# TensorEngine hand-over from the sine feed-forward to the second attention: scores of tile 0, the last second-layer products and the value-block transposes

A Trainium2 kernel in raw Bass, reviewed for correctness before it was run.

## The reference

~~~python
import numpy as np
import jax
import jax.numpy as jnp
def _softmax(x, axis=-1):
    return jax.nn.softmax(x, axis=axis)
def _gelu(x):
    return jax.nn.gelu(x, approximate=True)
def _silu(x):
    return jax.nn.silu(x)
def _sigmoid(x):
    return jax.nn.sigmoid(x)
def _layernorm(x, axis=-1, eps=1e-05):
    m = jnp.mean(x, axis=axis, keepdims=True)
    v = jnp.var(x, axis=axis, keepdims=True)
    return (x - m) / jnp.sqrt(v + eps)
def _scatter_add(tgt, idx, src, axis=0):
    return tgt.at[idx].add(src)
def _segment_sum(src, seg, n):
    return jax.ops.segment_sum(src, seg, n)
kernel_name = 'mk_xattn_ffn_d2_seqx_r4_8f4743'
def setup_inputs(seed: int=0):
    np.random.seed(seed)
    _w = jnp.asarray
    def _rec_inputs():
        import jax
        import jax.numpy as jnp
        _rk = jax.random.key(seed)
        x = -0.0002928 + 1 * jax.random.normal(jax.random.fold_in(_rk, 1), (4, 1024, 256), jnp.float32)
        _lenS = 1024 - jax.random.randint(jax.random.fold_in(_rk, 7), (4,), 0, max(1, 1024 // 4) + 1, jnp.int32)
        _lenS2 = 77 - jax.random.randint(jax.random.fold_in(_rk, 8), (4,), 0, max(1, 77 // 4) + 1, jnp.int32)
        _ctx_1024P = jax.random.normal(jax.random.fold_in(_rk, 11), (4, 16, 256), jnp.float32)
        _ctx_1024c = jax.random.dirichlet(jax.random.fold_in(_rk, 511), 0.3 * jnp.ones((16,), jnp.float32), (4, 77))
        _ctx_1024t = jnp.einsum('bsk,bkd->bsd', _ctx_1024c, _ctx_1024P)
        _ctx_1024t = _ctx_1024t * jax.lax.rsqrt(jnp.mean(jnp.square(_ctx_1024t)) + 1e-12) * 0.953939
        ctx_1024 = 4.13588e-05 + 0.999923 * (_ctx_1024t + 0.3 * jax.random.normal(jax.random.fold_in(_rk, 611), (4, 77, 256), jnp.float32))
        _validS = jnp.arange(1024)[None, :] < _lenS[:, None]
        _validS2 = jnp.arange(77)[None, :] < _lenS2[:, None]
        _causal = jnp.tril(jnp.ones((1024, 1024), dtype=bool))
        mask_BxSxS2_ik0 = jnp.where(jnp.broadcast_to(_validS2[:, None, :], (4, 1024, 77)), 0, 1).astype(jnp.int32)
        return (x, ctx_1024, mask_BxSxS2_ik0)
    x, ctx_1024, mask_BxSxS2_ik0 = _rec_inputs()
    def _L0_xattn_setup():
        import jax, jax.numpy as jnp
        import numpy as np
        HIDDEN = 256
        NUM_HEADS = 16
        HEAD_DIM = HIDDEN // NUM_HEADS
        SCALE = 1.0 / float(np.sqrt(HEAD_DIM))
        key = jax.random.key(seed)
        ks = jax.random.split(key, 10)
        B, SQ, SKV = (2, 512, 1024)
        init = 0.02
        return {'query_states': jax.random.normal(ks[0], (B, SQ, HIDDEN), dtype=jnp.float32), 'key_value_states': jax.random.normal(ks[1], (B, SKV, HIDDEN), dtype=jnp.float32), 'Wq': jax.random.normal(ks[2], (HIDDEN, HIDDEN), dtype=jnp.float32) * init, 'bq': jnp.zeros((HIDDEN,), dtype=jnp.float32), 'Wk': jax.random.normal(ks[3], (HIDDEN, HIDDEN), dtype=jnp.float32) * init, 'bk': jnp.zeros((HIDDEN,), dtype=jnp.float32), 'Wv': jax.random.normal(ks[4], (HIDDEN, HIDDEN), dtype=jnp.float32) * init, 'bv': jnp.zeros((HIDDEN,), dtype=jnp.float32), 'Wo': jax.random.normal(ks[5], (HIDDEN, HIDDEN), dtype=jnp.float32) * init, 'bo': jnp.zeros((HIDDEN,), dtype=jnp.float32)}
    _L0_xattn_all = _L0_xattn_setup()
    _L0_xattn_in = {k: v for k, v in _L0_xattn_all.items() if k in ('Wq', 'bq', 'Wk', 'bk', 'Wv', 'bv', 'Wo', 'bo')}
    del _L0_xattn_all
    def _L0_ffn_setup():
        import jax, jax.numpy as jnp
        import numpy as np
        B, S, D_MODEL, D_FF = (4, 512, 256, 1024)
        def _quantum_transform(hidden, theta, w_real, w_imag):
            imag = w_imag * jnp.sin(theta + hidden * 0.1)
            quantum_phase = jnp.cos(theta) * w_real + jnp.sin(theta) * w_imag
            return hidden + quantum_phase * imag * 0.1
        key = jax.random.key(seed)
        ks = jax.random.split(key, 8)
        return {'x': jax.random.normal(ks[0], (B, S, D_MODEL), dtype=jnp.float32), 'W1': jax.random.normal(ks[1], (D_MODEL, D_FF), dtype=jnp.float32) * (1.0 / np.sqrt(D_MODEL)), 'b1': jnp.zeros((D_FF,), dtype=jnp.float32), 'quantum_phases': jax.random.normal(ks[2], (D_FF,), dtype=jnp.float32) * (2.0 * np.pi), 'quantum_weights_real': jax.random.normal(ks[3], (D_FF,), dtype=jnp.float32) * 0.1, 'quantum_weights_imag': jax.random.normal(ks[4], (D_FF,), dtype=jnp.float32) * 0.1, 'W2': jax.random.normal(ks[5], (D_FF, D_MODEL), dtype=jnp.float32) * (1.0 / np.sqrt(D_FF)), 'b2': jnp.zeros((D_MODEL,), dtype=jnp.float32)}
    _L0_ffn_all = _L0_ffn_setup()
    _L0_ffn_in = {k: v for k, v in _L0_ffn_all.items() if k in ('W1', 'b1', 'quantum_phases', 'quantum_weights_real', 'quantum_weights_imag', 'W2', 'b2')}
    del _L0_ffn_all
    def _L1_xattn_setup():
        import jax, jax.numpy as jnp
        import numpy as np
        B, NKV, NQ, D, H = (4, 512, 256, 256, 16)
        HD = D // H
        key = jax.random.key(seed)
        ks = jax.random.split(key, 9)
        s = 0.02
        return {'x': jax.random.normal(ks[0], (B, NKV, D), jnp.float32), 'y': jax.random.normal(ks[1], (B, NQ, D), jnp.float32), 'mask': jax.random.randint(ks[2], (B, NQ, NKV), 0, 2, jnp.int32), 'W_kv': jax.random.normal(ks[3], (D, 2 * D), jnp.float32) * s, 'b_kv': jnp.zeros((2 * D,), jnp.float32), 'W_q': jax.random.normal(ks[4], (D, D), jnp.float32) * s, 'b_q': jnp.zeros((D,), jnp.float32), 'W_o': jax.random.normal(ks[5], (D, D), jnp.float32) * s, 'b_o': jnp.zeros((D,), jnp.float32)}
    _L1_xattn_all = _L1_xattn_setup()
    _L1_xattn_in = {k: v for k, v in _L1_xattn_all.items() if k in ('W_kv', 'b_kv', 'W_q', 'b_q', 'W_o', 'b_o')}
    del _L1_xattn_all
    def _L1_ffn_setup():
        import jax, jax.numpy as jnp
        import numpy as np
        BLOCK = 16
        _GRID = jnp.array([0.0, 0.5, 1.0, 1.5, 2.0, 3.0, 4.0, 6.0], dtype=jnp.float32)
        _MID = jnp.array([0.25, 0.75, 1.25, 1.75, 2.5, 3.5, 5.0], dtype=jnp.float32)
        def fp4_quant_dequant(x):
            shape = x.shape
            xb = x.reshape(shape[:-1] + (shape[-1] // BLOCK, BLOCK))
            scale = jnp.max(jnp.abs(xb), axis=-1, keepdims=True) / 6.0
            scale = jnp.maximum(scale, jnp.float32(1e-12))
            xn = xb / scale
            idx = jnp.searchsorted(_MID, jnp.abs(xn))
            q = _GRID[idx] * jnp.sign(xn) * scale
            return q.reshape(shape)
        def fp4_linear(x, w):
            xq = fp4_quant_dequant(x)
            wq = fp4_quant_dequant(w)
            return jnp.einsum('bsk,nk->bsn', xq, wq)
        key = jax.random.key(seed)
        k1, k2, k3, k4 = jax.random.split(key, 4)
        H, I = (256, 704)
        x = jax.random.normal(k1, (4, 1024, H), dtype=jnp.float32)
        w_gate = jax.random.normal(k2, (I, H), dtype=jnp.float32) * 0.02
        w_up = jax.random.normal(k3, (I, H), dtype=jnp.float32) * 0.02
        w_down = jax.random.normal(k4, (H, I), dtype=jnp.float32) * 0.02
        return {'x': x, 'w_gate': w_gate, 'w_up': w_up, 'w_down': w_down}
    _L1_ffn_all = _L1_ffn_setup()
    _L1_ffn_in = {k: v for k, v in _L1_ffn_all.items() if k in ('w_gate', 'w_up', 'w_down')}
    del _L1_ffn_all
    return {'x': x, 'ctx_1024': ctx_1024, 'mask_BxSxS2_ik0': mask_BxSxS2_ik0, 'L0_xattn_Wq': _L0_xattn_in['Wq'], 'L0_xattn_bq': _L0_xattn_in['bq'], 'L0_xattn_Wk': _L0_xattn_in['Wk'], 'L0_xattn_bk': _L0_xattn_in['bk'], 'L0_xattn_Wv': _L0_xattn_in['Wv'], 'L0_xattn_bv': _L0_xattn_in['bv'], 'L0_xattn_Wo': _L0_xattn_in['Wo'], 'L0_xattn_bo': _L0_xattn_in['bo'], 'L0_ffn_W1': _L0_ffn_in['W1'], 'L0_ffn_b1': _L0_ffn_in['b1'], 'L0_ffn_quantum_phases': _L0_ffn_in['quantum_phases'], 'L0_ffn_quantum_weights_real': _L0_ffn_in['quantum_weights_real'], 'L0_ffn_quantum_weights_imag': _L0_ffn_in['quantum_weights_imag'], 'L0_ffn_W2': _L0_ffn_in['W2'], 'L0_ffn_b2': _L0_ffn_in['b2'], 'L1_xattn_W_kv': _L1_xattn_in['W_kv'], 'L1_xattn_b_kv': _L1_xattn_in['b_kv'], 'L1_xattn_W_q': _L1_xattn_in['W_q'], 'L1_xattn_b_q': _L1_xattn_in['b_q'], 'L1_xattn_W_o': _L1_xattn_in['W_o'], 'L1_xattn_b_o': _L1_xattn_in['b_o'], 'L1_ffn_w_gate': _L1_ffn_in['w_gate'], 'L1_ffn_w_up': _L1_ffn_in['w_up'], 'L1_ffn_w_down': _L1_ffn_in['w_down']}
def reference(x, ctx_1024, mask_BxSxS2_ik0, L0_xattn_Wq, L0_xattn_bq, L0_xattn_Wk, L0_xattn_bk, L0_xattn_Wv, L0_xattn_bv, L0_xattn_Wo, L0_xattn_bo, L0_ffn_W1, L0_ffn_b1, L0_ffn_quantum_phases, L0_ffn_quantum_weights_real, L0_ffn_quantum_weights_imag, L0_ffn_W2, L0_ffn_b2, L1_xattn_W_kv, L1_xattn_b_kv, L1_xattn_W_q, L1_xattn_b_q, L1_xattn_W_o, L1_xattn_b_o, L1_ffn_w_gate, L1_ffn_w_up, L1_ffn_w_down):
    import jax
    import jax.numpy as jnp
    def _L0_xattn_ref(query_states, key_value_states, Wq, bq, Wk, bk, Wv, bv, Wo, bo):
        import jax, jax.numpy as jnp
        import numpy as np
        HIDDEN = 256
        NUM_HEADS = 16
        HEAD_DIM = HIDDEN // NUM_HEADS
        SCALE = 1.0 / float(np.sqrt(HEAD_DIM))
        B, SQ, _ = query_states.shape
        _, SKV, _ = key_value_states.shape
        q = query_states @ Wq.T + bq
        k = key_value_states @ Wk.T + bk
        v = key_value_states @ Wv.T + bv
        q = q.reshape(B, SQ, NUM_HEADS, HEAD_DIM).transpose(0, 2, 1, 3) * SCALE
        k = k.reshape(B, SKV, NUM_HEADS, HEAD_DIM).transpose(0, 2, 1, 3)
        v = v.reshape(B, SKV, NUM_HEADS, HEAD_DIM).transpose(0, 2, 1, 3)
        scores = jnp.einsum('bhqd,bhkd->bhqk', q, k)
        attn = jax.nn.softmax(scores, axis=-1)
        ctx = jnp.einsum('bhqk,bhkd->bhqd', attn, v)
        ctx = ctx.transpose(0, 2, 1, 3).reshape(B, SQ, HIDDEN)
        return ctx @ Wo.T + bo
    def _L0_ffn_ref(x, W1, b1, quantum_phases, quantum_weights_real, quantum_weights_imag, W2, b2):
        import jax, jax.numpy as jnp
        import numpy as np
        B, S, D_MODEL, D_FF = (4, 512, 256, 1024)
        def _quantum_transform(hidden, theta, w_real, w_imag):
            imag = w_imag * jnp.sin(theta + hidden * 0.1)
            quantum_phase = jnp.cos(theta) * w_real + jnp.sin(theta) * w_imag
            return hidden + quantum_phase * imag * 0.1
        hidden = jnp.einsum('bsd,df->bsf', x, W1) + b1
        q = _quantum_transform(hidden, quantum_phases, quantum_weights_real, quantum_weights_imag)
        act = jax.nn.relu(q)
        return jnp.einsum('bsf,fd->bsd', act, W2) + b2
    def _L1_xattn_ref(x, y, mask, W_kv, b_kv, W_q, b_q, W_o, b_o):
        import jax, jax.numpy as jnp
        import numpy as np
        B, NKV, NQ, D, H = (4, 512, 256, 256, 16)
        HD = D // H
        b, nkv, _ = x.shape
        nq = y.shape[1]
        kv = x @ W_kv + b_kv
        q = y @ W_q + b_q
        kv = kv.reshape(b, nkv, H, 2 * HD).transpose(0, 2, 1, 3)
        q = q.reshape(b, nq, H, HD).transpose(0, 2, 1, 3)
        k, v = (kv[..., :HD], kv[..., HD:])
        scores = jnp.einsum('bhqd,bhkd->bhqk', q, k) / jnp.sqrt(jnp.float32(HD))
        scores = jnp.where(mask[:, None, :, :] == 0, jnp.float32(-1e+20), scores)
        attn = jax.nn.softmax(scores, axis=-1)
        vals = jnp.einsum('bhqk,bhkd->bhqd', attn, v)
        vals = vals.transpose(0, 2, 1, 3).reshape(b, nq, D)
        return vals @ W_o + b_o
    def _L1_ffn_ref(x, w_gate, w_up, w_down):
        import jax, jax.numpy as jnp
        import numpy as np
        BLOCK = 16
        _GRID = jnp.array([0.0, 0.5, 1.0, 1.5, 2.0, 3.0, 4.0, 6.0], dtype=jnp.float32)
        _MID = jnp.array([0.25, 0.75, 1.25, 1.75, 2.5, 3.5, 5.0], dtype=jnp.float32)
        def fp4_quant_dequant(x):
            shape = x.shape
            xb = x.reshape(shape[:-1] + (shape[-1] // BLOCK, BLOCK))
            scale = jnp.max(jnp.abs(xb), axis=-1, keepdims=True) / 6.0
            scale = jnp.maximum(scale, jnp.float32(1e-12))
            xn = xb / scale
            idx = jnp.searchsorted(_MID, jnp.abs(xn))
            q = _GRID[idx] * jnp.sign(xn) * scale
            return q.reshape(shape)
        def fp4_linear(x, w):
            xq = fp4_quant_dequant(x)
            wq = fp4_quant_dequant(w)
            return jnp.einsum('bsk,nk->bsn', xq, wq)
        gate = fp4_linear(x, w_gate)
        y = fp4_linear(x, w_up)
        h = jax.nn.silu(gate) * y
        return fp4_linear(h, w_down)
    x = x + _L0_xattn_ref(_layernorm(x, axis=-1), ctx_1024, L0_xattn_Wq, L0_xattn_bq, L0_xattn_Wk, L0_xattn_bk, L0_xattn_Wv, L0_xattn_bv, L0_xattn_Wo, L0_xattn_bo)
    x = x + _L0_ffn_ref(_layernorm(x, axis=-1), L0_ffn_W1, L0_ffn_b1, L0_ffn_quantum_phases, L0_ffn_quantum_weights_real, L0_ffn_quantum_weights_imag, L0_ffn_W2, L0_ffn_b2)
    x = x + _L1_xattn_ref(ctx_1024, _layernorm(x, axis=-1), mask_BxSxS2_ik0, L1_xattn_W_kv, L1_xattn_b_kv, L1_xattn_W_q, L1_xattn_b_q, L1_xattn_W_o, L1_xattn_b_o)
    x = x + _L1_ffn_ref(_layernorm(x, axis=-1), L1_ffn_w_gate, L1_ffn_w_up, L1_ffn_w_down)
    return x
_drawn_inputs = setup_inputs
def setup_inputs(seed=0):
    import zlib
    import numpy as np
    out = dict(_drawn_inputs(seed))
    spreads = {'L0_xattn_bq': (0.0, 0.8),
     'L0_xattn_bk': (0.0, 2.0),
     'L0_xattn_bv': (0.0, 0.1),
     'L0_xattn_bo': (0.0, 0.1),
     'L0_ffn_b1': (0.0, 0.1),
     'L0_ffn_b2': (0.0, 0.1),
     'L1_xattn_b_kv': (0.0, 0.314),
     'L1_xattn_b_q': (0.0, 2.0),
     'L1_xattn_b_o': (0.0, 0.1)}
    factors = {'L0_xattn_Wq': 8.0,
     'L0_xattn_Wk': 8.0,
     'L0_ffn_quantum_phases': 8.0,
     'L0_ffn_quantum_weights_real': 35.628,
     'L0_ffn_quantum_weights_imag': 8.0,
     'L1_xattn_W_q': 21.365}
    for name, (base, spread) in spreads.items():
        noise = np.random.default_rng([zlib.crc32(name.encode()), seed]).standard_normal(out[name].shape)
        drawn = base * np.exp(spread * noise) if base else spread * noise
        out[name] = jnp.asarray(drawn.astype(out[name].dtype))
    for name, factor in factors.items():
        out[name] = (out[name] * factor).astype(out[name].dtype)
    return out
~~~

## The kernel before

This version passed the check below.

Parts that the change does not touch are left out, as marked.

~~~python
from collections import namedtuple
from contextlib import ExitStack
import concourse.bass as bass
from concourse import mybir
P = 128
ALU = mybir.AluOpType
ACT = mybir.ActivationFunctionType
AX = mybir.AxisListType
F32 = mybir.dt.float32
BF16 = mybir.dt.bfloat16
I32 = mybir.dt.int32
F32R = mybir.dt.float32r
B, S, D, KV = 4, 1024, 256, 77
H, HD = 16, 16
FF0, FF1 = 1024, 704
KC = D // P
R = S // P
T = B * R
HK = H * KV
NCH = -(-HK // P)
HKP = NCH * P
CH = [c * P // KV for c in range(NCH)]
NJ = 3
VW = HD + 1
QB = 16
V_SLOTS = [(c, h, max(CH[c], 8 * h), min(CH[c] + NJ, 8 * h + 8)) for c in range(NCH) for h in range(KC)
           if CH[c] < 8 * h + 8 and CH[c] + NJ > 8 * h]
NF1 = -(-FF1 // P)
ROWS = 32
NB = P // ROWS
PAIR = ROWS // HD
BH = KC * PAIR
EXP_GROUPS = [(0, 4), (4, 8), (8, 10)]
MAGIC = 1.5 * 2.0 ** 23
TWO_PI = 6.283185307179586
PI_IN = 3.1415925
TURNS = 0.1 / TWO_PI
MASKED = -1e20
ATT_FIRST, ATT_LOOP_FROM, ATT_LOOP_TO = -3, 5, T - 3
G = 4
NG = T // G
NF = FF0 // P
AHEAD = 3
GU_COLS = 2 * NF1 * D
W4_COLS = GU_COLS + KC * NF1 * P
W4_PIECES = ATT_LOOP_TO - ATT_LOOP_FROM
PIECE = W4_COLS // W4_PIECES
PB = PIECE // QB
# ... lines 49 to 75 left out
def in_banks(nc, prefix, plan):
    with ExitStack() as stack:
        return {name: stack.enter_context(nc.psum_tensor(f"{prefix}_{name}", [P, 512 * n], F32)) for name, n in plan}
def build(nc, x_in, ctx_in, mask_in, att0_in, att1_in, w1_in, w2_in, w4_in, cols_in, rows_in,
          blockmask_in, headmask_in, ident_in, out):
    with ExitStack() as ctx:
        def sb(name, shape, dt=F32):
            return ctx.enter_context(nc.sbuf_tensor(name, shape, dt))
        def sem(name):
            return ctx.enter_context(nc.semaphore(name))
# ... lines 86 to 125 left out
        tiles_s = placed(nc, "s", base, [
            ("xTs", [P, 2, 2, KC, G * P], F32R, 10624), ("turn", [P, 4, G * P], I32, 27008),
            ("arg", [P, 2, G * P], F32, 35200), ("pre", [P, 2, G * P], F32, 39296),
            ("sine", [P, 2, G * P], F32, 43392), ("hid", [P, 4, 2, G * P], F32R, 47488),
            ("full", [P, 2, G * P], F32, 63872), ("st", [P, G, 6], F32, 67968), ("mv", [P, G, 2], F32, 68064),
            ("rstd", [P, G, 1], F32, 68096)])
# ... lines 132 to 150 left out
        att0 = Attention(nc, sem, 0, g, tiles0, in_banks(nc, "a0", [
            ("psS0", 1), ("psS1", 1), ("psS2", 1), ("psS3", 1), ("psQ", 1), ("psT", 1), ("psO", 1), ("psY", 1)]))
        sine = Sine(nc, sem, g, tiles_s, in_banks(nc, "s", [
            ("psX0", 1), ("psX1", 1), ("psH0", 1), ("psH1", 1), ("psH2", 1), ("psH3", 1), ("psY0", 1), ("psY1", 1)]))
        att1 = Attention(nc, sem, 1, g, tiles1, in_banks(nc, "a1", [
            ("psQ", 1), ("psY", 1), ("psS0", 1), ("psS1", 1), ("psS2", 1), ("psS3", 1), ("psT", 1), ("psO", 1)]))
        fp4 = Fp4(nc, sem, g, tiles_f, in_banks(nc, "f", [("psB", 1), ("psY", 1), ("psGU", 3), ("psM", 2), ("psA", 1)]))
        with nc.Block() as block:
            @block.sync
            def _(sp):
                inputs.loads(sp)
                sp.wait_ge(w_split, 4)
                sp.dma_start(w4[:], w4_in).then_inc(in_w4, 16)
                sp.wait_ge(sine.h_mm, NF * NG)
                for b in range(B):
                    sp.dma_start(att1.mask[:, b * R * KV:(b + 1) * R * KV],
# ... lines 167 to 169 left out
            def _(dve):
                a, s = att0.vector(dve), sine.vector(dve)
                a.pads()
                inputs.angles(dve)
# ... lines 174 to 232 left out
                a.sums(1, 1)
                a.moments(1)
                s.eighth(NG - 1, 4)
                a.sums(2, 0)
                a.normalise(1, 1)
                a.moments(0)
                s.eighth(NG - 1, 5)
                s.eighth(NG - 1, 6)
                a.query_low(0, 0)
                att1.keys.bias_row(dve)
                a.pads()
                s.eighth(NG - 1, 7)
                a.masks(0)
                a.step_scores(0, 0)
                s.residual(NG - 1)
                a.step_input(0, 0)
                att1.keys.values(dve)
                f4.begin()
                for i in range(1, T):
                    a.step_scores(i, i % 2)
                    a.step_input(i, i % 2)
                    if i == 1:
                        att1.keys.projection_low(dve)
                    if 0 < i < B:
                        a.masks(i)
                    if i - T - 2 >= fp4.FIRST:
                        f4.step(i - T - 2)
                a.outputs(T - 2, 0)
                f4.pads()
                for n in range(2):
                    f4.weight_low(n)
                a.output_low(T - 2, 0)
                a.residual(T - 2)
                for n in range(2, fp4.LOWS):
                    f4.weight_low(n)
                f4.step(-2)
                a.outputs(T - 1, 1)
                f4.step(-1)
                a.output_low(T - 1, 1)
                a.residual(T - 1)
                for i in range(0, fp4.LAST):
                    f4.step(i)
            @block.gpsimd
            def _(pool):
                a, s = att0.gpsimd(pool), sine.gpsimd(pool)
                inputs.fill(pool)
                for i in range(ATT_FIRST, T):
                    a.step(i, i % 2)
                    if i >= T - G:
                        s.deviation(i - (T - G))
                s.add_bias(0)
                s.add_bias(1)
                s.deviation(G)
                s.add_bias(2)
                s.add_bias(3)
                for q in range(1, G):
                    s.deviation(G + q)
                for n in range(NG - 1):
                    for f in range(NF):
                        s.eighth(n, f)
                a, f4 = att1.gpsimd(pool), fp4.gpsimd(pool)
                for f in range(NF):
                    s.eighth(NG - 1, f)
                    if f in (0, 3, 4):
                        a.deviation((0, 3, 4).index(f), (0, 3, 4).index(f) % 2)
                a.add_bias(0)
                a.add_bias(1)
                for i in range(0, T + 2):
                    a.step(i, i % 2)
                    if i - T - 2 >= fp4.FIRST:
                        f4(i - T - 2)
                for i in range(0, fp4.LAST):
                    f4(i)
            @block.scalar
            def _(act):
                a, s = att0.scalar(act), sine.scalar(act)
                inputs.constants(act)
                inputs.sines(act)
                act.wait_ge(inputs.in_const, 16 * 4)
                att0.keys.key_copies(act)
                for i in range(ATT_FIRST, 0):
                    a.step(i, i % 2)
                att0.keys.value_copies(act)
                for i in range(0, T):
                    a.step(i, i % 2)
                    if i == 0:
                        att0.keys.projection_high(act)
                    if 0 < i < B:
                        att0.keys.later_keys(act, i)
                a.exponents(T - 1, 1, 0)
                s.input_high(0, 0)
                a.exponents(T - 1, 1, 1)
                s.input_high(0, 1)
                a.attended_high(T - 2, 0)
                a.exponents(T - 1, 1, 2)
                s.turns(0, 0)
                a.attended_high(T - 1, 1)
                s.turns(0, 1)
                s.sines(0, 0)
                s.turns(0, 2)
                for n in range(NG - 1):
                    for f in range(NF):
                        s.eighth(n, f)
                a, f4 = att1.scalar(act), fp4.scalar(act)
                s.eighth(NG - 1, 0)
                att1.keys.key_copies(act)
                s.eighth(NG - 1, 1)
                s.eighth(NG - 1, 2)
                s.eighth(NG - 1, 3)
                att1.keys.value_copy(act, 0)
                a.input_copy(0, 0)
                s.eighth(NG - 1, 4)
                s.eighth(NG - 1, 5)
                att1.keys.value_copy(act, 1)
                a.query_high(0, 0)
                s.eighth(NG - 1, 6)
                s.eighth(NG - 1, 7)
                for i in range(0, T):
                    a.step(i, i % 2)
                    if i == 0:
                        att1.keys.projection_high(act)
                    if 0 < i < B:
                        att1.keys.later_keys(act, i)
                    if i - T - 2 >= fp4.FIRST:
                        f4.step(i - T - 2)
                a.exponents(T - 1, 1, 0)
                for n in range(2):
                    f4.weight_copy(n)
                a.exponents(T - 1, 1, 1)
                a.attended_high(T - 2, 0)
                for n in range(2, 4):
                    f4.weight_copy(n)
                a.exponents(T - 1, 1, 2)
                for n in range(4, fp4.LOWS):
                    f4.weight_copy(n)
                f4.step(-2)
                for n in range(fp4.LOWS, len(fp4.groups)):
                    f4.weight_copy(n)
                a.attended_high(T - 1, 1)
                f4.step(-1)
                for i in range(0, fp4.LAST):
                    f4.step(i)
            @block.tensor
            def _(pe):
                a, s = att0.tensor(pe), sine.tensor(pe)
                pe.wait_ge(inputs.in_ctx, 16)
                pe.wait_ge(inputs.in_wk, 16)
                att0.keys.key_products(pe)
                pe.wait_ge(inputs.in_cols, 16)
                pe.wait_ge(inputs.in_const, 16 * 4)
                pe.wait_ge(inputs.in_w0, 32)
                for h in range(KC):
                    att0.keys.value_product(pe, h)
                att0.keys.bias_product(pe)
                a.input_transposes(0, 0)
                a.queries(0, 0)
                for i in range(0, T):
                    a.scores(i, i % 2)
                    a.step_rest(i, i % 2)
                    if i == 0:
                        att0.keys.value_transposes(pe)
                a.prob_transposes(T - 1, 1, 0)
                s.input_transposes(0, 0)
                a.prob_transposes(T - 1, 1, 1)
                s.input_transposes(0, 1)
                a.attended(T - 2, 0)
                a.prob_transposes(T - 1, 1, 2)
                a.projected(T - 2, 0)
                a.weighted_values(T - 1, 1)
                s.first_layer(0, 0)
                a.attended(T - 1, 1)
                s.first_layer(0, 1)
                a.projected(T - 1, 1)
                s.first_layer(0, 2)
                s.eighth(0, 0)
                pe.wait_ge(att0.x_done, T)
                for n in range(NG - 1):
                    for f in range(1 if n == 0 else 0, NF):
                        s.eighth(n, f)
                a, f4 = att1.tensor(pe), fp4.tensor(pe)
                s.eighth(NG - 1, 0)
                pe.wait_ge(in_w1, 16)
                att1.keys.key_products(pe)
                s.eighth(NG - 1, 1)
                s.eighth(NG - 1, 2)
                att1.keys.value_product(pe, 0)
                s.eighth(NG - 1, 3)
                pe.wait_ge(att1.keys.k_low, KC + 1)
                a.input_transposes(0, 0)
                s.eighth(NG - 1, 4)
                att1.keys.value_product(pe, 1)
                s.eighth(NG - 1, 5)
                a.queries(0, 0)
                s.eighth(NG - 1, 6)
                att1.keys.bias_product(pe)
                s.eighth(NG - 1, 7)
                pe.wait_ge(sine.pre_ready, NF * NG)
                a.scores(0, 0)
                s.eighth(NG, 0)
                a.step_rest(0, 0)
                pe.wait_ge(sine.x_done, 2 * NG)
                att1.keys.value_transposes(pe)
                for i in range(1, T):
                    a.scores(i, i % 2)
                    a.step_rest(i, i % 2)
                a.prob_transposes(T - 1, 1, 0)
                f4.weight_transposes(0, 2)
                a.prob_transposes(T - 1, 1, 1)
                f4.weight_transposes(2, 4)
                a.attended(T - 2, 0)
                a.prob_transposes(T - 1, 1, 2)
                a.projected(T - 2, 0)
                f4.weight_transposes(4, fp4.LOWS)
                a.weighted_values(T - 1, 1)
                f4.weight_transposes(fp4.LOWS, len(fp4.groups))
                f4.step(-1)
                a.attended(T - 1, 1)
                f4.step(0)
                a.projected(T - 1, 1)
                for i in range(1, fp4.LAST):
                    f4.step(i)
class Keys:
    def __init__(self, nc, sem, g, l, kblk, wo, kTs, vT, psK, psVT, psV):
        self.nc, self.g, self.l, self.psK, self.psVT, self.psV = nc, g, l, psK, psVT, psV
        if l == 0:
            g["key_sems"] = [sem(f"b_{n}") for n in ("k_mm", "k_high", "k_low", "vT_mm", "vT_ready", "bias_mm",
                                                     "bias_done", "wo_high")]
        self.k_mm, self.k_high, self.k_low, self.vT_mm, self.vT_ready, self.bias_mm, self.bias_done, self.wo_high = (
            g["key_sems"])
        self.v_mm, self.vblk_done, self.first_keys, self.more_keys = (
            sem(f"b{l}_{n}") for n in ("v_mm", "vblk_done", "first_keys", "more_keys"))
        self.kblk, self.wo, self.kTs, self.vT = kblk, wo, kTs, vT
    def key_products(self, pe):
        nc, l, ctxT, wat = self.nc, self.l, self.g["ctxT"], self.g["wat"][self.l]
        for h in range(KC):
            for k in range(KC):
                mm = nc.tensor.matmul(self.psK[h][:, 0:B * KV], wat[:, k, D + h * P:D + (h + 1) * P], ctxT[:, k, :],
                                      start=(k == 0), stop=(k == KC - 1))
            mm.then_inc(self.k_mm, 1)
    def value_product(self, pe, h):
        nc, l, ctxT, wat = self.nc, self.l, self.g["ctxT"], self.g["wat"][self.l]
        if l and h == 0:
            pe.wait_ge(self.k_low, KC * l + KC)
        if l and h == 1:
            pe.wait_ge(self.vT_ready, KC * l + 1)
        for k in range(KC):
            mm = nc.tensor.matmul(self.psVT[h][:, 0:B * KV], wat[:, k, 3 * D + h * P:3 * D + (h + 1) * P],
                                  ctxT[:, k, :], start=(k == 0), stop=(k == KC - 1))
        mm.then_inc(self.vT_mm, 1)
    def bias_product(self, pe):
        nc, l, wat, cols = self.nc, self.l, self.g["wat"][self.l], self.g["cols"]
        if l:
            pe.wait_ge(self.vT_ready, KC * l + KC)
        for k in range(KC):
            mm = nc.tensor.matmul(self.psV[1][:, 0:D],
                                  cols[:, C_BV + 2 * l + k:C_BV + 2 * l + k + 1].broadcast_to([P, P]),
                                  wat[:, k, 2 * D:3 * D], start=(k == 0), stop=(k == KC - 1))
        mm.then_inc(self.bias_mm, 1)
    def value_transposes(self, pe):
        pe.wait_ge(self.vT_ready, KC * (self.l + 1))
        for n, (c, h, _, _) in enumerate(V_SLOTS):
            if n == 1:
                pe.wait_ge(self.bias_done, self.l + 1)
            if n >= 3:
                pe.wait_ge(self.vblk_done, n - 2)
            off = (c * P) % KV
            for b in range(B):
                mm = self.nc.tensor.transpose(self.psV[n % 3][:, b * P:(b + 1) * P], self.vT[:, h, b, off:off + P],
                                              self.g["ident"][:])
            mm.then_inc(self.v_mm, 1)
    def key_copies(self, act):
        bk = C_BK + 2 * self.l
        for h in range(KC):
            act.wait_ge(self.k_mm, KC * self.l + h + 1)
            self.nc.scalar.activation(self.kTs[:, 0, h, :], self.psK[h][:, 0:B * KV], ACT.Identity,
                                      bias=self.g["cols"][:, bk + h:bk + h + 1]).then_inc(self.k_high, 1)
    def value_copy(self, act, h):
        act.wait_ge(self.vT_mm, KC * self.l + h + 1)
        self.nc.scalar.copy(self.vT[:, h].rearrange("p b (r k) -> p b r k", r=3),
                            self.psVT[h][:, 0:B * KV].rearrange("p (b k) -> p b k", b=B).unsqueeze(2)
                            .broadcast_to([P, B, 3, KV])).then_inc(self.vT_ready, 1)
    def value_copies(self, act):
        for h in range(KC):
            self.value_copy(act, h)
    def projection_high(self, act):
        self.nc.scalar.copy(self.wo[:, 0], self.g["wat"][self.l][:, :, 2 * D:3 * D]).then_inc(self.wo_high, 1)
    def head_block(self, b, n):
        return (self.kblk[:, :, b, :, n * KV:(n + 1) * KV],
                self.kTs[:, :, :, b * KV:(b + 1) * KV].bitcast(F32), self.g["pairmask"][:, n:n + 1])
    def first_keys_on_vector(self, dve):
        dve.wait_ge(self.k_low, KC * (self.l + 1))
        for n in range(PAIR):
            dst, src, mask = self.head_block(0, n)
            self.nc.vector.tensor_scalar(dst, src, mask, None, ALU.mult).then_inc(self.first_keys, 1)
    def later_keys(self, act, b):
        if b == 1:
            act.wait_ge(self.k_low, KC * (self.l + 1))
            act.wait_ge(self.g["pairmask_set"], 1)
        for n in range(PAIR):
            dst, src, mask = self.head_block(b, n)
            self.nc.scalar.activation(dst, src, ACT.Copy, scale=mask).then_inc(self.more_keys, 1)
    def key_lows(self, dve):
        bk = C_BK + 2 * self.l
        for h in range(KC):
            dve.wait_ge(self.k_high, KC * self.l + h + 1)
            self.nc.vector.scalar_tensor_tensor(self.kTs[:, 1, h, :], self.psK[h][:, 0:B * KV],
                                                self.g["cols"][:, bk + h:bk + h + 1],
                                                self.kTs[:, 0, h, :].bitcast(F32), ALU.add, ALU.subtract
                                                ).then_inc(self.k_low, 1)
    def bias_row(self, dve):
        l, rows = self.l, self.g["rows"]
        dve.wait_ge(self.bias_mm, self.l + 1)
        self.nc.vector.tensor_tensor(rows[:, 2 * l, :], rows[:, 2 * l, :], self.psV[1][:, 0:D],
                                     ALU.add).then_inc(self.bias_done, 1)
    def projection_low(self, dve):
        l, g = self.l, self.g
        dve.wait_ge(self.wo_high, self.l + 1)
        self.nc.vector.tensor_tensor(self.wo[:, 1], g["wat"][l][:, :, 2 * D:3 * D], self.wo[:, 0].bitcast(F32),
                                     ALU.subtract)
    def values(self, dve):
        nc, l, g = self.nc, self.l, self.g
        vb = g["vblk"][:].rearrange("p b (n w) -> p b n w", w=VW)
        if l == 0:
            nc.vector.tensor_copy(vb[:, :, :, HD:VW],
                                  g["blockmask"][:, :].unsqueeze(1).unsqueeze(3).broadcast_to([P, B, NCH * NJ, 1]))
        for n, (c, h, h0, h1) in enumerate(V_SLOTS):
            dve.wait_ge(self.v_mm, n + 1)
            i0, width, col = c * NJ + h0 - CH[c], h1 - h0, (h0 - 8 * h) * HD
            nc.vector.tensor_tensor(
                vb[:, :, i0:i0 + width, 0:HD],
                self.psV[n % 3][:].rearrange("p (b n) -> p b n", b=B)[:, :, col:col + width * HD]
                .rearrange("p b (n w) -> p b n w", w=HD),
                g["blockmask"][:, i0:i0 + width].unsqueeze(1).unsqueeze(3).broadcast_to([P, B, width, HD]),
                ALU.mult).then_inc(self.vblk_done, 1)
class Inputs:
    def __init__(self, nc, sem, g):
        self.nc, self.g = nc, g
        self.in_cols, self.in_const, self.in_ctx, self.in_wk, self.in_w0, self.ang_link, self.ang_ready, self.sin_ready = (
            sem(n) for n in ("in_cols", "in_const", "in_ctx", "in_wk", "in_w0", "ang_link", "ang_ready", "sin_ready"))
        self.expo_set, g["pairmask_set"] = sem("expo_set"), sem("pairmask_set")
        self.ang = g["ang"]
        self.linked = 0
    def loads(self, sp):
        g, x, wat = self.g, self.g["x"], self.g["wat"]
        xv = g["x_in"].rearrange("b (p r) d -> b p r d", r=R)
        w0 = g["att0_in"].rearrange("(k p) n -> p k n", p=P)
        sp.dma_start(g["ctxT"][:], g["ctx_in"].rearrange("(k p) n -> p k n", p=P)).then_inc(self.in_ctx, 16)
        sp.dma_start(wat[0][:, :, D:2 * D], w0[:, :, D:2 * D]).then_inc(self.in_wk, 16)
        sp.dma_start(x[:, 0:2, :], xv[0][:, 0:2, :]).then_inc(g["in_xa"], 16)
        sp.dma_start(wat[0][:, :, 0:D], w0[:, :, 0:D]).then_inc(self.in_w0, 16)
        sp.dma_start(wat[0][:, :, 2 * D:4 * D], w0[:, :, 2 * D:4 * D]).then_inc(self.in_w0, 16)
        sp.dma_start(x[:, 2:R, :], xv[0][:, 2:R, :]).then_inc(g["in_x0"], 16)
        for b in range(1, B):
            sp.dma_start(x[:, b * R:(b + 1) * R, :], xv[b]).then_inc(g["in_x"], 16)
        for n, name in enumerate(("w1_in", "w2_in")):
            sp.dma_start(g["w4"][:, n * KC * FF0:(n + 1) * KC * FF0].rearrange("p (k n) -> p k n",
                                                                             n=g[name].shape[1]),
                         g[name].rearrange("(k p) n -> p k n", p=P)).then_inc(g["in_ffn"], 16)
        sp.dma_start(wat[1][:], g["att1_in"].rearrange("(k p) n -> p k n", p=P)).then_inc(g["in_w1"], 16)
    def constants(self, act):
        g = self.g
        act.dma_start(g["cols"][:], g["cols_in"]).then_inc(self.in_cols, 16)
        for dst, src in ((g["ident"], "ident_in"), (g["headmask"], "headmask_in"), (g["rows"], "rows_in"),
                         (g["blockmask"], "blockmask_in")):
            act.dma_start(dst[:], g[src]).then_inc(self.in_const, 16)
        act.wait_ge(self.in_cols, 16)
    def fill(self, pool):
        nc, g = self.nc, self.g
        nc.gpsimd.memset(g["expo"][:, 0:1], -0.5).then_inc(self.expo_set, 1)
        nc.gpsimd.memset(g["expo"][:, 1:2], 1e-5).then_inc(self.expo_set, 1)
        pool.wait_ge(self.expo_set, 2)
        pool.wait_ge(self.in_const, 16 * 4)
        nc.gpsimd.tensor_copy(g["identb"][:], g["ident"][:])
    def pair_mask(self, dve):
        dve.wait_ge(self.in_const, 16 * 4)
        self.nc.vector.tensor_reduce(self.g["pairmask"][:], self.g["headmask"][:].rearrange("p (j n) -> p n j", n=PAIR),
                                     AX.X, ALU.add).then_inc(self.g["pairmask_set"], 1)
    def sines(self, act):
        act.wait_ge(self.ang_ready, 1)
        self.nc.scalar.activation(self.ang[:, 3, :], self.ang[:, 2, :], ACT.Sin).then_inc(self.sin_ready, 1)
    def link(self, dve, ins):
        self.linked += 1
        ins.then_inc(self.ang_link, 1)
        dve.wait_ge(self.ang_link, self.linked)
    def less_turns(self, dve, a, k, parts):
        nc = self.nc
        self.link(dve, nc.vector.tensor_scalar(k, a, 1.0 / TWO_PI, MAGIC, ALU.mult, ALU.add))
        self.link(dve, nc.vector.tensor_scalar(k, k, MAGIC, None, ALU.subtract))
        for part in parts:
            self.link(dve, nc.vector.scalar_tensor_tensor(a, k, -part, a, ALU.mult, ALU.add))
    def angles(self, dve):
        nc, ang, cols, thb = self.nc, self.ang, self.g["cols"], self.g["thb"]
        sn, cs = ang[:, 0, 0:8], ang[:, 0, 8:16]
        dve.wait_ge(self.in_cols, 16)
        self.link(dve, nc.vector.tensor_copy(sn, cols[:, C_TH:C_TH + 8]))
        self.less_turns(dve, sn, ang[:, 1, 0:8], (6.28125, TWO_PI - 6.28125))
        self.link(dve, nc.vector.scalar_tensor_tensor(thb[:], cols[:, C_B1:C_B1 + 8], 0.1, sn, ALU.mult, ALU.add))
        self.link(dve, nc.vector.tensor_scalar(cs, sn, TWO_PI / 4, None, ALU.add))
        self.less_turns(dve, cs, ang[:, 1, 8:16], (TWO_PI,))
        nc.vector.tensor_scalar(ang[:, 2, :], ang[:, 0, :], PI_IN, -PI_IN, ALU.min, ALU.max).then_inc(self.ang_ready, 1)
    def coefficients(self, dve):
# ... lines 634 to 703 left out
class Attention:
    def __init__(self, nc, sem, l, g, sb, banks):
# ... lines 706 to 721 left out
        self.shifted_ready, self.prob_mm, self.prob_ready, self.pv_mm, self.rden_set, self.on_ready = (
            sm(n) for n in ("shifted_ready", "prob_mm", "prob_ready", "pv_mm", "rden_set", "on_ready"))
        self.oT_mm, self.oT_high, self.oT_low, self.y_mm, self.x_done = (
            sm(n) for n in ("oT_mm", "oT_high", "oT_low", "y_mm", "x_done"))
        if l:
            self.mb_set = sm("mb_set")
# ... lines 728 to 735 left out
    def vector(self, dve):
# ... lines 737 to 777 left out
        def residual(t):
            wait(dve, self.y_mm, t + 1)
            wait(dve, self.bias_added, t + 1)
            nc.vector.tensor_tensor(x[:, t, :], x[:, t, :], psY[:, 0:D], ALU.add).then_inc(self.x_done, 1)
        def sums(t, u):
            if l == 0 and t == 0:
# ... lines 784 to 911 left out
    def tensor(self, pe):
# ... lines 913 to 964 left out
        def attended(t, u):
            wait(pe, self.on_ready, t + 1)
            wait(pe, self.x_done, t)
            transpose_pair(psY, on[:, u, :], self.oT_mm)
        def prob_transposes(t, u, n):
# ... lines 970 to 1008 left out
class Sine:
    def __init__(self, nc, sem, g, sb, banks):
        self.nc, self.g = nc, g
        self.st, self.mv, self.rstd, self.xTs, self.turn, self.arg, self.pre, self.sine, self.hid, self.full = (
            sb[n] for n in ("st", "mv", "rstd", "xTs", "turn", "arg", "pre", "sine", "hid", "full"))
        old_w = g["wat"][0][:].rearrange("p k n -> p (k n)")
        self.xhat = [old_w[:, n:n + D] for n in (D, 2 * D, 3 * D, 5 * D)]
# ... lines 1016 to 1022 left out
        self.xT_mm, self.xT_high, self.xT_low, self.h_mm, self.turn_ready, self.arg_ready, self.sine_ready = (
            sm(n) for n in ("xT_mm", "xT_high", "xT_low", "h_mm", "turn_ready", "arg_ready", "sine_ready"))
        self.pre_ready, self.hid_full, self.hid_low, self.hid_used, self.x_done = (
            sm(n) for n in ("pre_ready", "hid_full", "hid_low", "hid_used", "x_done"))
    def vector(self, dve):
        nc, x, coef, thb = self.nc, self.g["x"], self.g["coef"], self.g["thb"]
        st, mv, rstd, xhat, xTs = self.st, self.mv, self.rstd, self.xhat, self.xTs
        psH, psY, psX = self.psH, self.psY, self.psX
        def residual(s):
            wait(dve, self.hid_used, NF * (s + 1))
            wait(dve, self.bias_added, G * (s + 1))
            for b in range(2):
                xs = x[:, s * G + 2 * b:s * G + 2 * b + 2, :]
                nc.vector.tensor_tensor(xs, xs, psY[b], ALU.add).then_inc(self.x_done, 1)
        def sums(t):
            nc.vector.bn_stats(st[:, t % G, :], x[:, t, :]).then_inc(self.st_set, 1)
# ... lines 1039 to 1057 left out
        def transformed(s, f):
            n = NF * s + f
            wait(dve, self.sine_ready, n + 1)
            wait(dve, self.hid_full, n - 1)
            nc.vector.scalar_tensor_tensor(self.pre[:, f % 2, :], self.sine[:, f % 2, :], coef[:, f:f + 1],
                                           psH[f % 4][:], ALU.mult, ALU.add).then_inc(self.pre_ready, 1)
        def eighth(s, f):
# ... lines 1065 to 1108 left out
    def scalar(self, act):
# ... lines 1110 to 1117 left out
        def sines(s, f):
            n = NF * s + f
            wait(act, self.arg_ready, n + 1)
            wait(act, self.pre_ready, n - 1)
            nc.scalar.activation(self.sine[:, f % 2, :], self.arg[:, f % 2, :], ACT.Sin, scale=2.0 * PI_IN
                                 ).then_inc(self.sine_ready, 1)
        def activations(s, f):
# ... lines 1125 to 1148 left out
    def tensor(self, pe):
        nc, ident, w1, w2 = self.nc, self.g["ident"], self.g["w1"], self.g["w2"]
        xhat, xTs, hid, psH, psY, psX = self.xhat, self.xTs, self.hid, self.psH, self.psY, self.psX
        PARTS = ((1, 0), (0, 1), (0, 0))
# ... lines 1153 to 1162 left out
        def second_layer(s, f):
            wait(pe, self.hid_low, NF * s + f + 1)
            for q in range(G):
                if f == 0 and q % 2 == 0:
                    wait(pe, self.x_done, 2 * (s - 1) + q // 2 + 1)
                for a, b in PARTS:
                    mm = nc.tensor.matmul(psY[q // 2][:, q % 2, :], hid[:, f % 4, a, q * P:(q + 1) * P], w2[:, b, f, :],
# ... lines 1170 to 1188 left out
NX, NH = D // QB, FF1 // QB
OUT_TILES = 4
SG = 4
KICK = 1.5 * 2.0 ** 22
SEGMENTS = ((0, 512), (512, 1024), (1024, 2 * FF1))
HTA = 4
# ... lines 1195 to 1198 left out
class Fp4:
    FIRST, LAST = -10, T + 3
    LOWS = 2 * 2 * KC
    def __init__(self, nc, sem, g, sb, banks):
# ... lines 1203 to 1220 left out
        self.xT_mm, self.xT_high, self.xT_low, self.gu_mm, self.silu_ready, self.hid_ready = (sm(n) for n in (
            "xT_mm", "xT_high", "xT_low", "gu_mm", "silu_ready", "hid_ready"))
        self.hT_mm, self.hT_copied, self.y_mm, self.x_done, self.stored = (sm(n) for n in ("hT_mm", "hT_copied", "y_mm", "x_done", "stored"))
        self.w_mm, self.w_copied, self.w_low = (sm(n) for n in ("w_mm", "w_copied", "w_low"))
        gu = w4[:, 0:GU_COLS].rearrange("p (m j k) -> p m j k", m=2, j=NF1)
# ... lines 1226 to 1237 left out
    def vector(self, dve):
# ... lines 1239 to 1247 left out
        (xres_ready, hinv_set, hval_ready, hexp_set, kick_ready, hround_set, hres_ready, xT_high) = (
            self.xres_ready, self.hinv_set, self.hval_ready, self.hexp_set, self.kick_ready, self.hround_set, self.hres_ready, self.xT_high)
        (xT_low, gu_mm, silu_ready, hid_ready, y_mm, x_done, w_copied, w_low) = (
            self.xT_low, self.gu_mm, self.silu_ready, self.hid_ready, self.y_mm, self.x_done, self.w_copied, self.w_low)
        const_set, kick, hres = self.const_set, self.kick, self.hres
        own = [0]
# ... lines 1254 to 1257 left out
        def residual(t):
            wait(dve, y_mm, t + 1)
            nc.vector.tensor_tensor(x[:, t, :], x[:, t, :], psY[:, 0:D], ALU.subtract).then_inc(x_done, 1)
        def x_powers(t, u):
            wait(dve, xval_ready, t + 1)
# ... lines 1263 to 1421 left out
    def scalar(self, act):
# ... lines 1423 to 1432 left out
        LOWER = 1.0 - 2.0 ** -22
# ... lines 1434 to 1487 left out
    def tensor(self, pe):
# ... lines 1489 to 1493 left out
        (const_set, xres_ready, hres_ready, xT_mm, xT_low, gu_mm, silu_ready, hid_ready) = (
            self.const_set, self.xres_ready, self.hres_ready, self.xT_mm, self.xT_low, self.gu_mm, self.silu_ready, self.hid_ready)
        hT_mm, hT_copied, y_mm, x_done = self.hT_mm, self.hT_copied, self.y_mm, self.x_done
        w_mm, w_copied, w_low = self.w_mm, self.w_copied, self.w_low
        TERMS = [(k, a, b) for k in range(KC) for a, b in ((1, 0), (0, 1), (0, 0))]
        def down_product(t, u, c0, c1):
            if c0 == 0:
                wait(pe, x_done, t)
                wait(pe, hT_copied, 2 * t + 1)
            for c in range(c0, c1):
# ... lines 1504 to 1566 left out
    def stores(self, sp):
        x, out, x_done, stored = self.g["x"], self.g["out"], self.x_done, self.stored
        for t, n in [(t, OUT_TILES) for t in range(0, T - OUT_TILES, OUT_TILES)] + [(T - 4, 2), (T - 2, 1), (T - 1, 1)]:
            b, r = t // R, t % R
            sp.wait_ge(x_done, t + n)
            sp.dma_start(out[b].rearrange("(p r) d -> p r d", r=R)[:, r:r + n, :], x[:, t:t + n, :]
                         ).then_inc(stored, 16)
        sp.wait_ge(stored, 16 * (T // OUT_TILES + 2))
def kernel(x, ctx_1024, mask_BxSxS2_ik0, L0_xattn_Wq, L0_xattn_bq, L0_xattn_Wk, L0_xattn_bk, L0_xattn_Wv, L0_xattn_bv,
# ... lines 1576 to 1617 left out
    for name, a in arrays.items():
        a = np.ascontiguousarray(a)
        feeds[f"in_{name}"] = a
        args.append(nc.dram_tensor(f"in_{name}", a.shape, mybir.dt.from_np(a.dtype), kind="ExternalInput").ap())
    args.append(nc.dram_tensor("out_x", (B, S, D), F32, kind="ExternalOutput").ap())
# ... lines 1623 to 1626 left out
~~~

## The change

The kernel runs two attention layers, a sine feed-forward and an fp4 feed-forward as hand-synchronised instruction streams, with each phase started inside the tail of the one before. This version shortens the TensorEngine stream where the sine phase gives way to the second attention. After tile 0's scores, the last sine products and the rest of tile 0's step, the engine goes straight into the value-block transposes. Those are paced by their own semaphores: `vT_ready`, `bias_done` and `vblk_done`.

~~~diff
--- before.py
+++ after.py
@@ -429,9 +429,8 @@
                 pe.wait_ge(sine.pre_ready, NF * NG)
                 a.scores(0, 0)
                 s.eighth(NG, 0)
                 a.step_rest(0, 0)
-                pe.wait_ge(sine.x_done, 2 * NG)
                 att1.keys.value_transposes(pe)
                 for i in range(1, T):
                     a.scores(i, i % 2)
                     a.step_rest(i, i % 2)
~~~

## The check

The check is the build for the chip, then a run in the instruction-level simulator with its race detector on. The run must end, and the outputs must be finite and agree with the reference within bounds. The ways it can end:

A. it passes
B. a data race: two accesses to the same memory (SBUF, PSUM or DRAM) that nothing orders, a PSUM bank conflict among them
C. a semaphore race: a wait that different increments can meet, or an increment or clear that is not ordered with a wait and can change what the wait sees
D. deadlock or hang: instructions wait on each other for ever, whether the build finds the cycle, the simulator stops, or the run times out
E. NaN or inf turns up in an output or on the way
F. wrong values: finite, but they differ from the reference by more than the check allows
G. a read of memory that was never written or still holds another tile's data, or an access out of bounds
H. the build refuses the kernel: no space, an operand or instruction that the hardware rules do not allow, or a check of the builder such as low-precision accumulation
I. the chip stops the program with an error

## The review, before the run

The edit removes one TensorEngine wait, `pe.wait_ge(sine.x_done, 2 * NG)`, in front of `att1.keys.value_transposes(pe)`. No increment changes. The question is what that wait ordered and whether anything else still does.

**Banks.** `in_banks` closes its ExitStack on return, so each phase's plan should be laid over the same eight banks.
- Sine: psX0, psX1 = 0, 1; psH0–3 = 2–5; psY0, psY1 = 6, 7.
- att1: psQ 0, psY 1, psS0–3 = 2–5, psT 6, psO 7.

The constructor line that binds `psV` is not shown, so its banks must be inferred.
- `bias_product` writes `psV[1]` before `s.eighth(NG - 1, 7)`, after waiting for `vT_ready`. That puts it in the `psVT` bank, which sine no longer uses: most likely bank 1.
- `psV[0]` and `psV[2]` each take a full bank (B*P = 512 columns). psQ serves the inputs and queries, and psS0–3 hold tile 0's scores. That leaves psT and psO, banks 6 and 7, which are sine's psY0 and psY1.

**Last reader of banks 6 and 7.** DVE's `s.residual(NG - 1)` waits for `hid_used` = 64, reads `psY[b]` twice and raises `x_done` to 2*NG = 16. The removed wait named exactly that value.

**Remaining orders for the new writer.** `V_SLOTS` has 11 entries.
- n = 0 waits only for `vT_ready` >= 4. ScalarE raises it in `value_copy(act, 1)`, before `s.eighth(NG - 1, 6)`.
- n = 1 waits for `bias_done` >= 2. DVE issues `att1.keys.bias_row(dve)` before `s.eighth(NG - 1, 7)`, well ahead of the residual.
- n = 2 adds no wait.
- n >= 3 waits for `vblk_done`, which `att1.keys.values(dve)` raises after the residual. This is too late for n = 0 and n = 2.

**Indirect order through `a.step_rest(0, 0)`.** Its body is hidden. The prologue and epilogue imply `input_transposes(1, 1)` and `queries(1, 1)` at i = 0.
- Its inputs appear to be `a.normalise(1, 1)` and the release of psQ by `query_low(0, 0)`, both on DVE before the residual, plus ScalarE's input copy.
- DVE's `a.step_input(0, 0)` follows the residual, but it probably supplies `query_low(1)`, needed first by `a.scores(1, 1)` after the value transposes.
- `s.eighth(NG, 0)` flushes the final second-layer products. The `x_done` wait in `second_layer` is for f == 0 and concerns the previous group only.

No visible edge runs from the residual to transposes n = 0 and n = 2.

**Timing.** DVE does `a.masks(0)` and `a.step_scores(0, 0)` before the residual, while the TensorEngine has only one input transpose and one query ahead. The transpose can overwrite sums the residual has not read. The Trainium skill's PSUM page also says that a TensorE write and a VectorE read in one bank and quadrant collide and must be semaphore-guarded by bank.

**Checked and judged safe:**
- `a.scores(0, 0)` reuses psH banks 2–5 behind `pe.wait_ge(sine.pre_ready, NF * NG)`, which is kept.
- Banks 0 and 1 pass through `k_low` and `vT_ready` as before.
- `bias_done` still protects `psV[1]`.
- PE writes to banks 6 and 7 stay in issue order after sine's last products.
- Later uses of psT and psO follow slots n >= 3, whose `vblk_done` waits come after the residual in DVE order.
- Deadlock: a wait was removed and no increment, so no new cycle arises.
- Semaphore counts, shapes, dtypes and SBUF tiles are unchanged.
- Numerics: if the transpose lands first, the last four tiles add V data instead of the feed-forward output. An unordered access should be reported before that comparison.

**Least trust:** the first and third value transposes against `s.residual(NG - 1)` on banks 6 and 7. The doubt left is a hidden wait in `step_rest`, or a `psV` binding to other banks.

Chances: A 9%, B 84%, C 1%, D 1%, E 0.5%, F 3%, G 1%, H 0.3%, I 0.2%.

Forecast: B.

## The result

The version failed with a data race.

~~~text
PsumBankConflict: PSUM bank conflict (core 0): DVE READ(s_psY0) and the earlier PE WRITE(a1_psT) both use PSUM bank 6, partitions 0-31, and nothing orders them: the earlier instruction is PE instruction #3187 and engine DVE is only synchronized with PE instructions through #3170. Two engines may not access one 2048-byte PSUM bank within the same 32-partition quadrant at the same time, reads included and whether or not their bytes overlap (here partitions 0-127 on PE and 0-127 on DVE): the bank is one single-ported RAM per partition and the hardware does not arbitrate. On trn2 the NEFF runs to completion and NRT reports TRAINIUM_NC_ERROR_TYPE_PSUM_COLLISION (NRT_EXEC_COMPLETED_WITH_ERR, code 1004), a colliding read can return corrupted data and a colliding Activation or DVE write is mostly dropped; measured for every pairing of a PE write, an Activation read or write and a DVE read or write in one block, clean across quadrants and across banks. Order the two with a semaphore wait, or put them on different banks. (neuron-cc's scheduler fences such pairs, in a pass concourse does not run; Tile serializes the accesses to each PSUM bank.)
Prior Instruction I-12591 :  PE Matmult out=[dt.float32@a1_psT_set+256:[[512, 128], [1, 128]]] in=[dt.float32@ident_set:[[128, 128], [1, 128]], dt.float32@wat0_set+487:[[2048, 128], [1, 128]]] start_tensor_calc=True stop_tensor_calc=True is_transpose=True tile_size=(128, 128) tile_position=(0, 0) 
Current Instruction I-2210 : DVE TensorTensor wait:S[s_bias_added]>=32 out=[dt.float32@x_set+7168:[[8192, 128], [1, 512]]] in=[dt.float32@x_set+7168:[[8192, 128], [1, 512]], dt.float32@s_psY0_set:[[512, 128], [1, 512]]] op=AluOpType.add  update:S[s_x_done]++1
~~~

## Why

**What the edit removed.** The deleted line, `pe.wait_ge(sine.x_done, 2 * NG)`, made the TensorEngine wait until the sine phase's last residual had read its PSUM sums. `NG` is 8, so the value is 16. Each of the 8 residual calls raises `x_done` twice, so 16 is reached only after both reads of the last call.

**The shared banks.** Each phase declares its own plan through `in_banks`, and the plans lie over the same eight banks. Sine's `psY0` is seventh in its list. In att1's list `psT` is seventh. The message confirms that both are bank 6.

**The reader.** The DVE instruction adds into `x_set+7168` over 512 columns. 7168 / 256 is tile 28, which is `s * G` for s = 7 and b = 0. Its wait, `S[s_bias_added]>=32`, is `G * (s + 1)` for the same s. It is therefore the first add of `s.residual(NG - 1)`, reading `psY[0]`.

**The writer.** The PE instruction is a transpose through `ident` into `a1_psT_set+256`, which is the `b * P` slice for b = 2 in `value_transposes`. Its input is `wat0_set+487`. A row of `vT` per (h, b) is 3 × 77 = 231 columns. 2 × 231 = 462 leaves 25, and `(c * P) % KV` is 25 for c = 2. This fits slot n = 2, `psV[2]`, if `vT` begins at column 0 of `wat0`; the binding itself is on a line left out.

**Why nothing orders them.** The residual waits for `hid_used` = 64. That puts sine's own products before the read, but says nothing about later PE writes. In `value_transposes`, slots 0 to 2 wait for `vT_ready`, and slot 1 onwards also follows `bias_done`. The DVE raises `bias_done` in `att1.keys.bias_row(dve)`, which stands before the residual in its stream. The first `vblk_done` comes from `att1.keys.values(dve)`, after the residual, and only slots n >= 3 wait for it.

Inside the sine phase, `second_layer` guards these banks with `wait(pe, self.x_done, 2 * (s - 1) + q // 2 + 1)`. For s = 7 this reaches only 14, the previous group's reads. The last group has no successor there, so the deleted line was the guard that did this job at the phase boundary.

The TensorEngine therefore reached the transposes while the DVE still had the residual ahead of it. The checker saw PE #3187 write bank 6 and then the DVE read it, with the DVE synchronised with PE only through #3170.

**Repair.** No repair was run on this version. The smallest one is to put `pe.wait_ge(sine.x_done, 2 * NG)` back before `att1.keys.value_transposes(pe)` (not run here, but it gives back the earlier text, which passed). It is a cure: a true write-after-read order, since `x_done` is raised by the reading instructions themselves.

**Not settled.** The message shows bank 6 only. Whether `psV[0]` is `psO`, and so whether slot 0 likewise conflicts with sine's `psY1` in bank 7, is not shown. Which PE instruction #3170 is, and how far the outputs would have been off, are not shown either.

## On a chip

It can do harm on a chip, depending on when the two instructions run. The Trainium skill's PSUM page says that a TensorE write and a VectorE access overlapping in one bank and quadrant raise `PSUM_COLLISION`, status 1004, and that colliding reads mostly return wrong data. By the code, even without overlap in time, a transpose that lands first replaces sine sums that the residual then adds into x; neither was run on hardware.

## The review in hindsight

The review was right in both letter and place. The deciding step was to ask who last read the banks that the value transposes reuse. It counted the bank plans out to banks 6 and 7, found `s.residual(NG - 1)` as the last reader, and saw that "The removed wait named exactly that value."

`bias_done` is raised before the residual, and `vblk_done` after it but too late for slots 0 and 2. The message's pair is one it named: the offset 487 fits the third transpose against the first add of the residual.

It did not see how `psV` is bound, and it said so: "so its banks must be inferred". It inferred psT and psO from which banks were otherwise taken. The run confirms psT; psO in bank 7 remains an inference. No real flaw decided anything.

## What to carry to other kernels

When a wait at a phase boundary is removed, find the last reader of every PSUM bank that the next phase writes, by counting the banks in both plans rather than comparing tensor names. A wait that proves the data was ready for the reader does not prove the reader has finished. Check the first trips of a rotating buffer separately: a wait that starts at n >= 3 leaves the first three writes to be ordered by something else. For each wait that remains, place its increment before or after the old read in the reader's stream.
